# A change to a kernel

A Trainium2 kernel in raw Bass. Each change is traced through the code before it is run; then its result is given, and at the end why.

## The inputs

From the reference program:

~~~python
kernel_name = 'mk_decoder_preln_d1_seqx_r4_db1b48'
~~~

The reference program's inputs, by name, type and shape:

~~~text
x: float32 [4, 1024, 256]
ctx_1024: float32 [4, 77, 256]
L0_attn_Wq: float32 [256, 256]
L0_attn_Wk: float32 [256, 256]
L0_attn_Wv: float32 [256, 256]
L0_attn_Wo: float32 [256, 256]
L0_ffn_W_exp: float32 [256, 1024]
L0_ffn_b_exp: float32 [1024]
L0_ffn_up_weights: float32 [10, 512, 2, 2]
L0_ffn_up_bias: float32 [1024]
L0_ffn_down_weights: float32 [10, 512, 2, 2]
L0_ffn_W_con: float32 [1024, 256]
L0_ffn_b_con: float32 [256]
L0_ffn_down_bias: float32 [256]
~~~

## The kernel

This version passes the check below. Parts that the changes do not touch are left out, as marked.

~~~python
from contextlib import ExitStack
import concourse.bass as bass
from concourse import mybir
F32 = mybir.dt.float32
BF16 = mybir.dt.bfloat16
ALU = mybir.AluOpType
ACT = mybir.ActivationFunctionType
AX = mybir.AxisListType
P = 128
B, L, D = 4, 1024, 256
NH, HD = 16, 16
S = 77
HID = 1024
KD = D // P
TT = L // P
HALF = 512
# ... lines 17 to 23 stand in the diff
STACK = len(Q_PART) * HD
LN_EPS, Z_EPS = 1e-5, 1e-5
W_BLK = 28
CB = -(-L // W_BLK)
TAIL = L - (W_BLK - 1) * CB
T = S + W_BLK - 1
BIG = 1e30
N_STAGE, LOW = 10, 7
DC = D + 1
CH, GRP, RING = 13, 8, 16
PAIR, LANES = 2, 64
A_PAIRS = 5
FILL = -(-W_BLK * (T + 1) * CB // P)
def attention_steps():
    return [(g, qc, kt) for g in range(NG) for qc in range(L // HALF) for kt in range((qc + 1) * HALF // P)]
def norm_units(kind, b, gap=0):
# ... lines 40 to 46 stand in the diff
        return ([("stats", kind, b, i), ("stats", kind, b, j), ("variance",) + tiles, ("root",) + tiles],
# ... lines 48 to 54 stand in the diff
    for n, units in enumerate(parts):
        upto = len(fill) * sum(weight[:n + 1]) // sum(weight)
# ... lines 57 to 74 stand in the diff
                      + [("backward", w, t) for t in reversed(range(early))] + path(w, 0))
# ... lines 76 to 85 stand in the diff
    def steps_of(b):
        return [([("scores", b, n + 1, 0)] if n + 1 < ns else []) + ([("products", b, n - 1)] if n else [])
                + ([("scores", b, n + 1, 1)] if n + 1 < ns else []) for n in range(ns)] + [[("products", b, ns - 1)]]
# ... lines 89 to 106 stand in the diff
    plan += hidden(2, 1) + flat(woven(singles(hidden(2, 0)), ready(3))) + outs(2, 1) + outs(2, 0)
    plan += hidden(3, 0) + hidden(3, 1) + outs(3, 0) + outs(3, 1)
    return plan
ON_SCALAR = ("turn_x", "qk", "value", "turn_s", "turn_f", "dist")
ITEM_KINDS = ("context", "w_exp", "turn_x", "qk", "value", "wo", "turn_s", "dist", "coef", "chain", "up", "w1", "down", "along", "turn_f", "out")
def layer(nc, x, ctx_in, Wq, Wk, Wv, Wo, W_exp, b_exp, up_w, up_b, down_w, W_con, b_con, down_b, out):
    steps = attention_steps()
    NS = len(steps)
# ... lines 115 to 117 left out
    def span(n):
        g, qc, kt = steps[n]
        q0 = max(qc * HALF, kt * P)
        return q0, (qc + 1) * HALF - q0
    plan = make_plan()
    item_of = {u: k for k, u in enumerate(u for u in plan if u[0] in ITEM_KINDS)}
# ... lines 124 to 135 left out
    def made(*unit):
        return item_of[unit] // 2 + 1
    def bank(*unit):
        return item_of[unit] % 2
    qk_dram = nc.dram_tensor("qk_parts", (B, 2, PARTS, D, L), BF16, kind="Internal").ap()
    dist_dram = nc.dram_tensor("dist", (B, P * FILL), F32, kind="Internal").ap()
# ... lines 142 to 144 left out
    def by_row(dram, b):
        return dram[b, 0:W_BLK * (T + 1) * CB].rearrange("(w t c) -> t w c", w=W_BLK, t=T + 1)[0:S]
    with ExitStack() as ctx:
        def sb(name, shape, dt=F32):
            return ctx.enter_context(nc.sbuf_tensor(name, shape, dt))
        def sem(name):
            return ctx.enter_context(nc.semaphore(name))
        X = sb("X", [P, B, TT, D])
        CTX = sb("CTX", [S, B, D])
        CTXT = sb("CTXT", [P, B, KD, S])
        AA = sb("AA", [S, B])
        IDENT = sb("IDENT", [P, P])
        ONES = sb("ONES", [P, S])
        WOP = sb("WOP", [P, 2, D])
        BIAS = sb("BIAS", [P, D])
        BEFF = sb("BEFF", [P, HT])
# ... lines 161 to 163 left out
        W2E = sb("W2E", [P, HT, DC])
# ... lines 165 to 208 left out
        BACK = [view_back()] * B
# ... lines 210 to 222 left out
        TB = view(2 * HALF).rearrange("p (q t e) -> p q t e", q=2, e=32)
        ZERO = TB.rearrange("p q t e -> p (q t e)")[:, 0:FILL]
# ... lines 225 to 232 left out
        ROWB = W2E.rearrange("p m d -> p (m d)")[0:2 * HT, 768:768 + P]
        QUADS = MATRIX.rearrange("p m k -> p (m k)")[0:64, 0:4 * 2 * LOW * HT].rearrange("p (k u s m) -> p k u s m", k=4, u=2, s=LOW)
        PICK = W1R.rearrange("p m d -> p (m d)")[:, 0:4 * LOW * 2 * HT].rearrange("p (i u s v m) -> p i u s v m", i=2, u=2, s=LOW, v=2)
        BIT = W1R.rearrange("p m d -> p (m d)")[:, 512:512 + 2 * LOW].rearrange("p (x s) -> p x s", x=2)
        WIDEN = W1R.rearrange("p m d -> p (m d)")[0:64, 640:640 + LOW * P].rearrange("p (s q) -> p s q", s=LOW)
        CHOOSE = W2E.rearrange("p m d -> p (m d)")[:, 0:3 * 2 * P].rearrange("p (u v q) -> p u v q", u=3, v=2)
        LEVEL = [W2E.rearrange("p m d -> p (m d)")[:, 896:896 + 256], W2E.rearrange("p m d -> p (m d)")[:, 1152:1152 + 512]]
        W1E = MIXA.rearrange("p r d -> p (r d)")[:, 0:KD * HID].rearrange("p (k h) -> p k h", k=KD)
        psS = ctx.enter_context(nc.psum_tensor("psS", [P, 2, 2, HALF], F32))
        psO = ctx.enter_context(nc.psum_tensor("psO", [P, 2, HALF], F32))
# ... lines 243 to 248 stand in the diff
        s_bias_in = sem("s_bias_in")
        s_x_in = [sem(f"s_x_in{b}") for b in range(B)]
        s_ready = sem("s_ready")
        s_free = [sem("s_free_even"), sem("s_free_odd")]
# ... lines 253 to 261 left out
        s_sq = sem("s_sq")
        s_mask = sem("s_mask")
        s_av = sem("s_av")
# ... lines 265 to 271 stand in the diff
        s_upto = sem("s_upto")
        s_path = sem("s_path")
        s_dsk_in = [sem("s_dsk_even"), sem("s_dsk_odd")]
# ... lines 275 to 278 left out
        s_path_out = [[sem(f"s_path_out{b}_{i}") for i in range(2)] for b in range(B)]
        s_pt_in = [[sem(f"s_pt_in{b}_{h}") for h in range(2)] for b in range(B)]
        s_coef_in = sem("s_coef_in")
# ... lines 282 to 309 left out
        def mixed(u, st, r):
            return mix_of[(2 * r + 1,) if (u, st) == (0, LOW) else (u, st, r)] + 1
        block = ctx.enter_context(nc.Block())
        @block.sync
        def _(sp):
# ... lines 315 to 329 stand in the diff
                    dst = qk_dram[b, i].rearrange("c (m p) t -> m p c t", m=2)[m]
                    sp.dma_start(dst, QP[:, m, i]).then_inc(s_parts_out, 16)
                sp.wait_ge(s_parts_out, b * 64 + 32 * (m + 1))
            def stack_in(b, g):
                if b * NG + g >= 2:
                    sp.wait_ge(s_qk, (b * NG + g - 1) * 2 * NS // NG)
                for slot in range(len(Q_PART)):
                    rows = slice(slot * HD, (slot + 1) * HD)
# ... lines 338 to 360 stand in the diff
                for i in range(PAIR):
                    b = PAIR * w + i
                    sp.dma_start(by_step(path_dram, b)[:, g * GRP:(g + 1) * GRP], MARK[32 * i:32 * i + W_BLK, n % 2]
                                 ).then_inc(s_path_out[b][n % 2], 16)
            def path_in(b, h):
                if b < PAIR:
                    sp.wait_ge(s_ready, ready("value", B - 1, TT // 2 - 1))
                    sp.wait_ge(s_split, 8 * B)
                else:
                    sp.wait_ge(s_ready, ready("along", b - PAIR, TT // 2 - 1))
                groups = T // GRP - (early // GRP if h else 0)
                for i in range(2):
                    sp.wait_ge(s_path_out[b][i], 16 * ((groups + 1 - i) // 2))
                mid, wide = early_lane, W_BLK - 1
                if h:
                    sp.dma_start(PT[:, b % PAIR, mid * CB:wide * CB].rearrange("p (w c) -> p w c", c=CB), by_row(path_dram, b)[:, mid:wide]
                                 ).then_inc(s_pt_in[b][1], 16)
                    sp.dma_start(PT[:, b % PAIR, wide * CB:L], by_row(path_dram, b)[:, wide, 0:TAIL]).then_inc(s_pt_in[b][1], 16)
                else:
                    sp.dma_start(PT[:, b % PAIR, 0:mid * CB].rearrange("p (w c) -> p w c", c=CB), by_row(path_dram, b)[:, 0:mid]
                                 ).then_inc(s_pt_in[b][0], 16)
# ... lines 382 to 388 stand in the diff
                    if w == 0:
                        sp.wait_ge(s_dsk0, 1)
                else:
                    sp.wait_ge(s_row, w * (T + 1) + (k - 1) * CH + 1)
                for i in range(PAIR):
                    sp.dma_start(DSK[32 * i:32 * i + W_BLK, k % 2], by_step(dist_dram, PAIR * w + i)[:, k * CH:(k + 1) * CH]
                                 ).then_inc(s_dsk_in[k % 2], 16)
            early_lane = HALF // CB
            early = early_lane - early_lane % GRP
            place = {u: k for k, u in enumerate(plan)}
            first = [max(place["qk", b, 3], place["scores", b - 1, 3 * NS // NG, 0]) if b else 0 for b in range(B)]
            late = [max(place["qk", b, 7], place["scores", b - 1, NS - 1, 1]) if b else 0 for b in range(B)]
            for at_unit, u in enumerate(plan):
                kind = u[0]
                if kind == "qk" and u[2] % 4 == 3:
                    parts_out(u[1], u[2] // 4)
# ... lines 405 to 418 stand in the diff
                elif kind == "forward" and u[2] % CH == 0 and u[2] and u[2] + CH < T:
                    distances(u[1], u[2] // CH + 1)
# ... lines 421 to 424 left out
                elif kind == "out":
                    _, b, i = u
                    sp.wait_ge(s_free[bank(*u)], made(*u))
                    sp.dma_start(out[b].rearrange("(t p) d -> p t d", p=P)[:, 2 * i:2 * i + 2], OUTB[:, i % 2]).then_inc(s_out[i % 2], 16)
            for i in range(2):
                sp.wait_ge(s_out[i], 16 * B * TT // 4)
        @block.gpsimd
        def _(pool):
            n_const = [0]
            def const(ins):
                ins.then_inc(s_const, 1)
# ... lines 436 to 442 left out
            pool.wait_ge(s_const, n_const[0])
            const(pool.affine_select(out=IDENT[:], in_=IDENT[:], compare_op=ALU.not_equal, fill=1.0, base=0,
                                     pattern=[[-1, P]], channel_multiplier=1))
            for b in range(PAIR):
                lanes = slice(32 * b, 32 * b + 32)
                pool.wait_ge(s_const, n_const[0])
                const(pool.affine_select(out=START[lanes], in_=START[lanes], compare_op=ALU.is_ge, fill=0.0,
                                         base=L, pattern=[[-1, CB + 1]], channel_multiplier=-CB))
                pool.wait_ge(s_const, n_const[0])
# ... lines 452 to 464 stand in the diff
                if n < 3:
                    pool.wait_ge(s_ready, ready("coef", 1))
                elif g == 1:
                    pool.wait_ge(s_pair, mixed(0, N_STAGE - 1, HT // 2 - 1))
                if n >= 3:
                    old = chains[n - 3]
                    pool.wait_ge(s_ready, ready(*old) if old[2] < LOW - 1 else ready("chain", old[1], LOW - 1, 1))
                for v in range(2):
                    pool.tensor_copy(CHOOSE[:, n % 3, v].rearrange("p (h x l) -> p h x l", x=2, l=1 << st),
                                     IDENT[:].rearrange("p (h x l) -> p h x l", x=2, l=1 << st)[:, :, v].unsqueeze(2).to_broadcast(
                                         [P, P >> (st + 1), 2, 1 << st])).then_inc(s_choose, 1)
# ... lines 476 to 481 left out
            for u in plan:
# ... lines 483 to 485 left out
                elif kind == "base":
                    b = u[1]
                    if b:
                        for i in range(2):
                            pool.wait_ge(s_free[bank("out", b - 1, i)], max(made("out", b - 1, i), made("out", b - 1, i + 2)))
                    pool.wait_ge(s_xn, max(normal_of["ffn", b, i] for i in range(TT // 2)) + 1)
                    pool.wait_ge(s_bias, 1)
                    pool.tensor_tensor(out=XB, in0=X[:, b], in1=BIAS[:].unsqueeze(1).to_broadcast([P, TT, D]), op=ALU.add
                                       ).then_inc(s_base, 1)
# ... lines 495 to 500 stand in the diff
                        choose(n)
                elif kind == "bias":
                    for n in range(LOW - 1, LOW + 1):
                        choose(n)
                elif kind == "w1" and u[1] == 3:
                    for i in range(4):
                        pool.wait_ge(s_free[bank("w1", i)], made("w1", i))
                    pool.dma_start(W1R[:, :, 0:D], W_con.rearrange("(m p) d -> p m d", p=P)).then_inc(s_wcon_in, 16)
        @block.scalar
        def _(act):
            for u in plan:
                kind = u[0]
                if kind == "root":
                    _, what, b, t0, t1 = u
                    act.wait_ge(s_var, norm_of[u[1:]] + 1)
                    nc.scalar.activation(SD[:, t0:t1], VE[:, t0:t1], ACT.Sqrt).then_inc(s_sd, 1)
                elif kind == "turn_x":
                    _, b, i = u
                    h, k = i // 2, i % 2
                    act.wait_ge(s_ready, ready(*u))
                    nc.scalar.activation(XNT[:, k, h * HALF:(h + 1) * HALF], psW[:, bank(*u)], ACT.Copy).then_inc(s_free[bank(*u)], 1)
                elif kind == "qk":
                    _, b, i = u
                    m, s, h = i // 4, (i // 2) % 2, i % 2
# ... lines 525 to 531 stand in the diff
                elif kind == "scores":
                    _, b, n, a = u
                    q0, N = span(n)
# ... lines 535 to 539 left out
                elif kind == "value":
                    _, b, i = u
# ... lines 542 to 545 left out
                    ins.then_inc(s_free[bank(*u)], 1)
                elif kind == "turn_s":
                    _, b, i = u
# ... lines 549 to 552 left out
                    SNT, SQT = BACK[b][0:2]
                    nc.scalar.activation(SNT[:, k, h * HALF:(h + 1) * HALF], psW[:, bank(*u)], ACT.Copy)
                    nc.scalar.activation(SQT[:, k, h * HALF:(h + 1) * HALF], psW[:, bank(*u)], ACT.Square).then_inc(s_free[bank(*u)], 1)
                elif kind == "turn_f":
                    _, b, i = u
                    h, k = i // 2, i % 2
                    act.wait_ge(s_ready, ready(*u))
                    nc.scalar.activation(XFT[b % 2][:, k, h * HALF:(h + 1) * HALF], psW[:, bank(*u)], ACT.Copy).then_inc(s_free[bank(*u)], 1)
# ... lines 561 to 567 stand in the diff
                                         ).then_inc(s_free[bank(*u)], 1)
                    act.wait_ge(s_free[bank(*u)], made(*u))
                    nc.scalar.activation(DN[0:S, h * HALF:(h + 1) * HALF], DSQ[0:S, h * HALF:(h + 1) * HALF],
                                         ACT.Sqrt).then_inc(s_dn, 1)
                elif kind == "up" and u[1] % 2 == 0:
                    m = u[1]
                    act.wait_ge(s_ready, ready(*u))
                    nc.scalar.activation(W1R[:, m], psW[:, bank(*u), 0:DC], ACT.Copy, scale=weight(0, LOW, 0, 0, m // 2)).then_inc(s_part, 1)
                    nc.scalar.activation(W1R[:, m + 1], psW[:, bank(*u), 0:DC], ACT.Copy, scale=weight(0, LOW, 1, 0, m // 2)
                                         ).then_inc(s_free[bank(*u)], 1)
                elif kind == "mix":
                    _, g, st, r = u
                    a, c = pair(st, r)
                    old, new = HOME[g, st]
                    if (g, st) == (1, N_STAGE - 1):
                        act.wait_ge(s_wcon_in, 16)
                        act.wait_ge(s_ready, ready("chain", 1, LOW - 1, 1))
# ... lines 585 to 593 left out
                elif kind == "hidden":
                    _, b, h, m = u
# ... lines 596 to 600 left out
                    nc.scalar.activation(HGE[:, h, m], psS[:, (n % 4) // 2, n % 2], ACT.Gelu,
                                         bias=BEFF[:, m:m + 1]).then_inc(s_gelu, 1)
        @block.vector
        def _(dve):
            n_vec = [0]
            def vec(ins):
                ins.then_inc(s_vec, 1)
                n_vec[0] += 1
# ... lines 609 to 617 left out
            def heads_out(b, n):
                g, qc, kt = steps[n]
# ... lines 620 to 684 left out
            def mark(w, g):
                rows, r = slice(g * GRP, (g + 1) * GRP), g * GRP % RING
                n = T // GRP - 1 - g
                done = w * T // GRP + n
# ... lines 689 to 697 left out
            for u in plan:
# ... lines 699 to 713 left out
                elif kind == "stats":
                    _, what, b, i = u
# ... lines 716 to 724 left out
                elif kind == "variance":
                    _, what, b, t0, t1 = u
# ... lines 727 to 732 left out
                elif kind == "rstd":
                    _, what, b, t0, t1 = u
# ... lines 735 to 737 left out
                elif kind == "normal":
                    _, what, b, i = u
# ... lines 740 to 746 left out
                elif kind == "qk":
                    _, b, i = u
                    m, s, h = i // 4, (i // 2) % 2, i % 2
# ... lines 750 to 756 stand in the diff
                        dve.wait_ge(s_split, b * 8 + i)
                    nc.vector.scalar_tensor_tensor(out=R1, in0=psW[:, bank(*u)], scalar=0.25 if s == 0 else 1.0,
                                                   in1=part[0], op0=ALU.mult, op1=ALU.subtract).then_inc(s_free[bank(*u)], 1)
                    dve.wait_ge(s_free[bank(*u)], made(*u))
# ... lines 761 to 765 left out
                        heads_out(*u[1:])
                elif kind in ("wo", "along"):
                    _, b, i = u
# ... lines 769 to 784 stand in the diff
                        nc.vector.tensor_copy(MIXA[:, :, D], COEFH[:, 96:96 + HT]).then_inc(freed, 1)
                    else:
                        settled()
# ... lines 788 to 796 left out
                        nc.vector.tensor_tensor(out=COEFL[:].rearrange("p u s v m -> p (u s v m)"),
                                                in0=PICK[:, 0].rearrange("p u s v m -> p (u s v m)"),
                                                in1=PICK[:, 1].rearrange("p u s v m -> p (u s v m)"), op=ALU.add).then_inc(freed, 1)
                elif kind == "chain":
                    _, g, k, v = u
                    st, n = (LOW - 1 - k if g == 0 else k), 1 << k
# ... lines 803 to 807 left out
                    for x in range(nv):
                        ins = nc.vector.tensor_tensor(out=to[:, x], in0=src[:, x],
# ... lines 810 to 820 left out
                elif kind == "mix":
                    _, g, st, r = u
                    a, c = pair(st, r)
                    old, new = HOME[g, st]
                    cols = slice(0, DC if g == 0 else D)
# ... lines 826 to 828 left out
                    for o, d in enumerate((a, c)):
                        ins = nc.vector.scalar_tensor_tensor(out=new[:, d, cols], in0=old[:, c, cols], scalar=weight(g, st, o, 1, r),
# ... lines 831 to 845 left out
                elif kind == "out":
                    _, b, i = u
# ... lines 848 to 855 left out
        def _(pe):
# ... lines 857 to 859 left out
            def scores(b, n, a):
                g, qc, kt = steps[n]
# ... lines 862 to 870 left out
                ins.then_inc(s_qk, 1)
            def products(b, n):
                g, qc, kt = steps[n]
# ... lines 874 to 881 stand in the diff
                if kt == 0 and o >= 2:
                    pe.wait_ge(s_o_read, o - 1)
                for j in range(GH):
                    ins = nc.tensor.matmul(psO[32 * j:32 * j + 32, o % 2, q0 - qc * HALF:q0 - qc * HALF + N],
# ... lines 886 to 895 stand in the diff
                    if u[1] == 0:
                        pe.wait_ge(s_ctx_in, 16)
                    for k in range(KD):
                        ins = nc.tensor.transpose(W[:, k * S:(k + 1) * S], CTX[:, u[1], k * P:(k + 1) * P], IDENT[0:S, 0:S])
# ... lines 900 to 906 left out
                elif kind in ("turn_x", "turn_s", "turn_f"):
                    _, b, i = u
                    h, k = i // 2, i % 2
                    what = {"turn_x": "x", "turn_s": "student", "turn_f": "ffn"}[kind]
                    pe.wait_ge(s_xn, normal_of[what, b, 2 * h + 1] + 1)
                    for t in range(4):
                        ins = nc.tensor.transpose(W[:, t * P:(t + 1) * P], XN[:, 4 * h + t, k * P:(k + 1) * P], IDENT[:])
# ... lines 914 to 929 stand in the diff
                                                   WQKV[:, k, 2 * D:3 * D], start=k == 0, stop=k == KD - 1)
                elif kind == "scores":
                    scores(*u[1:])
                elif kind == "products":
# ... lines 934 to 941 stand in the diff
                                                   start=g == 0, stop=g == 1)
# ... lines 943 to 954 stand in the diff
                        for k in range(4):
                            n = 2 * LOW * HT
                            ins = nc.tensor.transpose(W[0:64, k * n:(k + 1) * n], RAWL[:, k], IDENT[0:n, 0:n])
# ... lines 958 to 961 left out
                    else:
                        pe.wait_ge(s_free[bank("coef", 0)], made("coef", 0))
# ... lines 964 to 966 left out
                elif kind == "chain":
                    _, g, k, v = u
                    st, n = (LOW - 1 - k if g == 0 else k), 1 << k
# ... lines 970 to 994 left out
                elif kind == "along":
                    _, b, i = u
# ... lines 997 to 1003 left out
                elif kind == "hidden":
                    _, b, h, m = u
                    n = hidden_of[b, h, m]
                    if m == 0:
                        pe.wait_ge(s_free[bank("turn_f", b, 2 * h + 1)], made("turn_f", b, 2 * h + 1))
# ... lines 1009 to 1014 left out
                elif kind == "out":
                    _, b, i = u
                    h = i // 2
                    pe.wait_ge(s_gelu, hidden_end(b, h))
                    for j in range(2):
                        c = (2 * (i % 2) + j) * P
# ... lines 1021 to 1027 stand in the diff
FROM_LEFT = [W_BLK] + list(range(W_BLK - 1)) + list(range(W_BLK, 32))
FROM_RIGHT = list(range(1, 32)) + [31]
_INS = ['x', 'ctx_1024', 'L0_attn_Wq', 'L0_attn_Wk', 'L0_attn_Wv', 'L0_attn_Wo', 'L0_ffn_W_exp', 'L0_ffn_b_exp',
        'L0_ffn_up_weights', 'L0_ffn_up_bias', 'L0_ffn_down_weights', 'L0_ffn_W_con', 'L0_ffn_b_con', 'L0_ffn_down_bias']
def kernel(**inputs):
# ... lines 1033 to 1037 left out
    for name in _INS:
        a = np.ascontiguousarray(inputs[name])
        arrays[f"in_{name}"] = a
        args.append(nc.dram_tensor(f"in_{name}", a.shape, mybir.dt.from_np(a.dtype), kind="ExternalInput").ap())
    args.append(nc.dram_tensor("out_0", (B, L, D), F32, kind="ExternalOutput").ap())
# ... lines 1043 to 1045 left out
~~~

## The check

Each version is built for the chip and then run in the instruction-level simulator with its race detector on. The run must end, and the outputs must be finite and agree with the reference within bounds. A version can fail by a data race, a semaphore race, a deadlock, NaN or inf, wrong values, a read of memory that it has not written, or a refusal by the build. The simulator fills memory that was never written with NaN and refuses most reads of bytes that still belong to an earlier tile.

## Change 1, to the kernel above

~~~diff
--- before.py
+++ after.py
@@ -17,7 +17,7 @@
 HT = HID // P
 NG = 4
 GH = NH // NG
-LEAD, SLACK, LAST = 8, 3, 9
+LEAD, LAST = 10, 8
 PARTS = 3
 Q_PART = [0, 0, 0, 1, 1, 2]
 K_PART = [0, 1, 2, 0, 1, 0]
@@ -40,7 +40,12 @@
     pause, all_tiles = [("pause",)] * gap, (kind, b, 0, TT)
     return ([("stats", kind, b, i) for i in range(TT // 2)] + [("variance",) + all_tiles] + pause + [("root",) + all_tiles] + pause
             + [("rstd",) + all_tiles] + [("normal", kind, b, i) for i in range(TT // 2)])
-def half_norms(kind, turn, b, adds, ends, first=0):
+def half_norm(kind, turn, b, h, add, end):
+    tiles = (kind, b, TT // 2 * h, TT // 2 * (h + 1))
+    i, j = 2 * h, 2 * h + 1
+    return (add + [("stats", kind, b, i), ("stats", kind, b, j), ("variance",) + tiles, ("root",) + tiles, ("rstd",) + tiles,
+                   ("normal", kind, b, i), ("normal", kind, b, j), (turn, b, i), (turn, b, j)] + end)
+def half_norms(kind, turn, b, adds, first=0):
     def part(h):
         tiles = (kind, b, TT // 2 * h, TT // 2 * (h + 1))
         i, j = 2 * h, 2 * h + 1
@@ -48,7 +53,7 @@
                 [("rstd",) + tiles, ("normal", kind, b, i), ("normal", kind, b, j), (turn, b, i), (turn, b, j)])
     (s0, n0), (s1, n1) = part(first), part(1 - first)
     a0, a1 = adds[2 * first:2 * first + 2], adds[2 - 2 * first:4 - 2 * first]
-    return a0 + s0 + a1 + n0 + s1 + ends[first] + n1 + ends[1 - first]
+    return a0 + s0 + a1 + n0 + s1 + n1
 def woven(parts, fill, weight=None):
     weight = weight or [1] * len(parts)
     out, done = [], 0
@@ -57,18 +62,39 @@
         out.append(units + fill[done:upto])
         done = upto
     return out
+HALVED = ("qk", "value", "wo", "dist")
+SIZE = dict(qk=17, value=17, wo=17, dist=34, turn_x=5, turn_s=5, turn_f=5, up=5, w1=5, down=9, chain=5, coef=9, context=2, w_exp=5,
+            mix=9, bias=4, stats=3, variance=2, root=1, rstd=1, normal=3, pause=4)
+def in_halves(units):
+    return [v for u in units for v in ([("half",) + u, u] if u[0] in HALVED else [u])]
+def spread(steps, fill, due=()):
+    due = dict(due)
+    fill = in_halves(fill)
+    size = lambda u: SIZE[u[1]] / 2 if u[0] == "half" else SIZE[u[0]] / (2 if u[0] in HALVED else 1)
+    total, done, out = sum(size(u) for u in fill), 0, []
+    left = list(fill)
+    for n, units in enumerate(steps):
+        units = list(units)
+        must = max([k + 1 for k, u in enumerate(left) if due.get(u, len(steps)) <= n], default=0)
+        while left and (must > 0 or done + size(left[0]) / 2 <= total * (n + 1) / len(steps) or n == len(steps) - 1):
+            done += size(left[0])
+            units.append(left.pop(0))
+            must -= 1
+        out.append(units)
+    return out
 def flat(parts):
     return [u for units in parts for u in units]
 def make_plan():
     ns = len(attention_steps())
-    front = lambda b, gap=2: norm_units("x", b, gap) + [("turn_x", b, i) for i in range(4)] + [("qk", b, i) for i in range(8)]
-    def back(b, gap=2):
-        return norm_units("student", b, gap) + flat([("turn_s", b, 2 * h), ("turn_s", b, 2 * h + 1), ("dist", b, h)] for h in range(2))
-    def quick_back(b):
-        return half_norms("student", "turn_s", b, wo(b), [[("dist", b, h)] for h in range(2)])
+    turns = lambda b: [("turn_x", b, i) for i in range(4)]
+    front = lambda b, gap=2: norm_units("x", b, gap) + turns(b) + [("qk", b, i) for i in range(8)]
     values = lambda b: [("value", b, i) for i in range(TT // 2)]
     both = lambda b: [("scores", b, 0, a) for a in range(2)]
     wo = lambda b: [("wo", b, i) for i in range(TT // 2)]
+    def back(b, gap=2):
+        return norm_units("student", b, gap) + flat([("turn_s", b, 2 * h), ("turn_s", b, 2 * h + 1), ("dist", b, h)] for h in range(2))
+    def half_back(b, h):
+        return half_norm("student", "turn_s", b, h, wo(b)[2 * h:2 * h + 2], [("dist", b, h)])
     early = HALF // CB - HALF // CB % GRP
     warp = lambda w: ([("warp_start", w)] + [("forward", w, t) for t in range(T)] + [("moves", w)]
                       + [("backward", w, t) for t in reversed(range(early, T))] + path(w, 1)
@@ -76,10 +102,10 @@
     path = lambda w, h: [("path", PAIR * w + i, h) for i in range(PAIR)]
     along = lambda b: [("along", b, i) for i in range(TT // 2)]
     ready = lambda b: along(b) + norm_units("ffn", b) + [("turn_f", b, i) for i in range(4)] + [("base", b)]
-    quick_ready = lambda b, first: half_norms("ffn", "turn_f", b, along(b), [[], []], first) + [("base", b)]
+    quick_ready = lambda b, first: half_norms("ffn", "turn_f", b, along(b), first) + [("base", b)]
     chain = lambda u: [("chain", u, k, 0) for k in range(1, LOW)] + [("chain", u, LOW - 1, 1)]
     pairs = lambda u, st: [("mix", u, st, r) for r in range(HT // 2)]
-    up = [("coef", i) for i in range(3)] + chain(0) + [("up", m) for m in range(HT)]
+    up = [("up", m) for m in range(HT)]
     mixes = pairs(0, 8) + pairs(0, 9) + [("bias",)]
     down = ([("w1", i) for i in range(4)] + chain(1) + pairs(1, 9) + pairs(1, 8) + pairs(1, 7)
             + [("down", i) for i in range(HT // 2)])
@@ -89,18 +115,30 @@
     hidden = lambda b, h: [("hidden", b, h, m) for m in range(HT)]
     outs = lambda b, h: [("out", b, 2 * h + i) for i in range(TT // 4)]
     singles = lambda units: [[u] for u in units]
-    plan = front(0, 0) + [("w_exp", i) for i in range(4)] + up + both(0) + values(0)
-    for b, fill in ((0, [("context", i) for i in range(B)] + front(1) + mixes + down[:11]),
-                    (1, wo(0) + front(2) + back(0) + down[11:])):
+    qc = L // HALF
+    whole, short = ns // NG, ns // NG // (qc + 1)
+    value_due = lambda b: {("value", b, i): (2 * i if i < 2 else short + 2 * i) for i in range(TT // 2)}
+    wo_due = lambda b: {("wo", b, i): whole + short - 1 if i < 2 else 2 * whole - 1 for i in range(TT // 2)}
+    side = [("qk", 0, i) for i in range(8)]
+    links = chain(0)
+    wexp = [("w_exp", i) for i in range(4)]
+    plan = norm_units("x", 0, 0) + [("bits",)] + turns(0) + [("coef", i) for i in range(3)] + side[:4]
+    plan += flat([a, c] for a, c in zip(side[4:] + values(0)[:3], links)) + values(0)[3:] + wexp + both(0)
+    for b, fill, due in ((0, up + [("context", i) for i in range(B)] + front(1) + mixes + down, {}),
+                         (1, values(1)[:2] + wo(0)[:2] + values(1)[2:] + wo(0)[2:] + front(2) + back(0), {**value_due(1), **wo_due(0)})):
         steps = steps_of(b)
-        plan += steps[0] + flat(woven(steps[1:-3], fill)) + flat(steps[-3:-1]) + both(b + 1) + steps[-1] + values(b + 1)
+        if b == 0:
+            plan += flat(spread(steps[:-3], fill)) + flat(steps[-3:-1])
+        else:
+            plan += flat(spread(steps[:-8], fill, due)) + flat(spread(steps[-8:-1], half_back(1, 0)))
+        plan += both(b + 1) + steps[-1]
     steps = steps_of(2)
-    third = (woven(steps[:LEAD], quick_back(1)) + woven(steps[LEAD:-8], front(3)) + steps[-8:-2] + [steps[-2] + both(3)] + steps[-1:]
-             + singles(values(3)))
+    head = values(2)[:2] + half_back(1, 1) + values(2)[2:]
+    third = (spread(steps[:LEAD], head, value_due(2)) + spread(steps[LEAD:-8], front(3)) + steps[-8:-2] + [steps[-2] + both(3)] + steps[-1:])
     steps = steps_of(3)
-    fourth = woven(steps[:-LAST], wo(2) + back(2))
-    plan += flat(third[:LEAD + SLACK]) + flat(woven(third[LEAD + SLACK:] + fourth, warp(0))) + flat(steps[-LAST:])
-    plan += quick_back(3) + quick_ready(0, 0)
+    fourth = spread(steps[:-LAST], values(3)[:2] + wo(2)[:2] + values(3)[2:] + wo(2)[2:] + back(2), {**value_due(3), **wo_due(2)})
+    plan += flat(third[:LEAD]) + flat(woven(third[LEAD:] + fourth, warp(0))) + flat(spread(steps[-LAST:-1], half_back(3, 0))) + steps[-1]
+    plan += half_back(3, 1) + quick_ready(0, 0)
     rest = [hidden(0, 0) + hidden(0, 1), ready(1), outs(0, 0) + outs(0, 1), hidden(1, 0) + hidden(1, 1), outs(1, 0) + outs(1, 1)]
     pieces = singles(rest[0][:HT]) + woven(singles(rest[0][HT:]), rest[1]) + singles(rest[2] + rest[3] + rest[4])
     plan += flat(woven(pieces, warp(1), [4 if piece[0][0] == "out" else 1 for piece in pieces])) + quick_ready(2, 1)
@@ -243,6 +281,7 @@
         psW = ctx.enter_context(nc.psum_tensor("psW", [P, 2, HALF], F32))
         s_const = sem("s_const")
         s_w_in = sem("s_w_in")
+        s_wo_in = sem("s_wo_in")
         s_ones = sem("s_ones")
         s_ctx_in = sem("s_ctx_in")
         s_we_in = sem("s_we_in")
@@ -265,7 +304,7 @@
         s_o_read = sem("s_o_read")
         s_ont = sem("s_ont")
         s_dn = sem("s_dn")
-        s_dist_out = [sem(f"s_dist_out{b}") for b in range(B)]
+        s_dist_out = [[sem(f"s_dist_out{b}_{h}") for h in range(2)] for b in range(B)]
         s_zero = sem("s_zero")
         s_dsk0 = sem("s_dsk0")
         s_kind = sem("s_kind")
@@ -315,15 +354,25 @@
             sp.dma_start(X[:, 0], x[0].rearrange("(t p) d -> p t d", p=P)).then_inc(s_x_in[0], 16)
             for i, w in enumerate((Wq, Wk, Wv)):
                 sp.dma_start(WQKV[:, :, i * D:(i + 1) * D], w.rearrange("(k p) n -> p k n", p=P)).then_inc(s_w_in, 16)
-            sp.dma_start(CTX[:], ctx_in.rearrange("b s d -> s b d")).then_inc(s_ctx_in, 16)
+            for u, w in enumerate((up_w, down_w)):
+                sp.dma_start(W2E.rearrange("p m d -> p (m d)")[u * LOW * HT:(u + 1) * LOW * HT, 0:256],
+                             w[0:LOW].rearrange("s (m q) o i -> (s m) (q o i)", m=HT)).then_inc(s_coef_in, 16)
+                sp.dma_start(W2E.rearrange("p m d -> p (m d)")[12 * u:12 * (u + 1), 256:768],
+                             w[LOW:N_STAGE].rearrange("s (r p) o i -> (s r) (p o i)", p=P)).then_inc(s_coef_in, 16)
+                sp.dma_start(ROWB[HT * u:HT * (u + 1)], (b_exp, up_b)[u].rearrange("(m p) -> m p", p=P)).then_inc(s_coef_in, 16)
             sp.dma_start(WE.rearrange("p u j q -> p (u j q)")[:, 0:KD * HID].rearrange("p (k h) -> p k h", k=KD),
                          W_exp.rearrange("(k p) h -> p k h", p=P)).then_inc(s_we_in, 16)
-            for j in range(GH):
-                for e in range(2):
-                    sp.dma_start(WOP[32 * j + HD * e:32 * j + HD * (e + 1)],
-                                 Wo.rearrange("(g e j d) n -> j e d g n", g=2, e=2, j=GH)[j, e]).then_inc(s_w_in, 16)
             sp.dma_start(BIAS[:], b_con.rearrange("(a n) -> a n", a=1).to_broadcast([P, D])).then_inc(s_bias_in, 16)
             sp.dma_start(BIAS2, down_b.rearrange("(a n) -> a n", a=1).to_broadcast([P, D])).then_inc(s_bias_in, 16)
+            def later_inputs():
+                sp.dma_start(CTX[:], ctx_in.rearrange("b s d -> s b d")).then_inc(s_ctx_in, 16)
+                for j in range(GH):
+                    for e in range(2):
+                        sp.dma_start(WOP[32 * j + HD * e:32 * j + HD * (e + 1)],
+                                     Wo.rearrange("(g e j d) n -> j e d g n", g=2, e=2, j=GH)[j, e]).then_inc(s_wo_in, 16)
+                sp.wait_ge(s_const, N_CONST)
+                for b in range(B):
+                    sp.dma_start(dist_dram[b].rearrange("(p n) -> p n", p=P), ZERO).then_inc(s_zero, 16)
             def parts_out(b, m):
                 for i in range(2):
                     sp.wait_ge(s_split, b * 8 + 4 * m + 2 * i + 2)
@@ -338,23 +387,16 @@
                     for i, (dst, part) in enumerate(((QST, Q_PART), (KST, K_PART))):
                         src = qk_dram[b, i, part[slot]].rearrange("(g j d) t -> g d j t", g=NG, j=GH)[g]
                         sp.dma_start(dst[rows, g % 2], src).then_inc(s_stack[g % 2], 16)
-            def dist_out(b):
-                sp.wait_ge(s_dn, b * 2 + 2)
-                if b == 0:
+            def dist_out(b, h):
+                sp.wait_ge(s_dn, b * 2 + h + 1)
+                if b == 0 and h == 0:
                     sp.wait_ge(s_zero, 16 * B)
-                wide = (W_BLK - 1) * CB
-                sp.dma_start(by_row(dist_dram, b)[:, 0:W_BLK - 1], BACK[b][3][0:S, 0:wide].rearrange("p (w c) -> p w c", w=W_BLK - 1)
-                             ).then_inc(s_dist_out[b], 16)
-                sp.dma_start(by_row(dist_dram, b)[:, W_BLK - 1, 0:TAIL], BACK[b][3][0:S, wide:L]).then_inc(s_dist_out[b], 16)
-            for u, w in enumerate((up_w, down_w)):
-                sp.dma_start(W2E.rearrange("p m d -> p (m d)")[u * LOW * HT:(u + 1) * LOW * HT, 0:256],
-                             w[0:LOW].rearrange("s (m q) o i -> (s m) (q o i)", m=HT)).then_inc(s_coef_in, 16)
-                sp.dma_start(W2E.rearrange("p m d -> p (m d)")[12 * u:12 * (u + 1), 256:768],
-                             w[LOW:N_STAGE].rearrange("s (r p) o i -> (s r) (p o i)", p=P)).then_inc(s_coef_in, 16)
-                sp.dma_start(ROWB[HT * u:HT * (u + 1)], (b_exp, up_b)[u].rearrange("(m p) -> m p", p=P)).then_inc(s_coef_in, 16)
-            sp.wait_ge(s_const, N_CONST)
-            for b in range(B):
-                sp.dma_start(dist_dram[b].rearrange("(p n) -> p n", p=P), ZERO).then_inc(s_zero, 16)
+                mid, wide = early_lane, W_BLK - 1
+                first, last = (0, mid) if h == 0 else (mid, wide)
+                sp.dma_start(by_row(dist_dram, b)[:, first:last],
+                             BACK[b][3][0:S, first * CB:last * CB].rearrange("p (w c) -> p w c", c=CB)).then_inc(s_dist_out[b][h], 16)
+                if h:
+                    sp.dma_start(by_row(dist_dram, b)[:, wide, 0:TAIL], BACK[b][3][0:S, wide * CB:L]).then_inc(s_dist_out[b][1], 16)
             def path_out(w, g):
                 n = T // GRP - 1 - g
                 sp.wait_ge(s_path, w * T // GRP + n + 1)
@@ -382,7 +424,9 @@
             def distances(w, k):
                 if k < 2:
                     for i in range(PAIR):
-                        sp.wait_ge(s_dist_out[PAIR * w + i], 32)
+                        sp.wait_ge(s_dist_out[PAIR * w + i][0], 16)
+                        if k:
+                            sp.wait_ge(s_dist_out[PAIR * w + i][1], 32)
                         if w:
                             for j in range(2):
                                 sp.wait_ge(s_path_out[i][j], 16 * ((T // GRP + 1 - j) // 2))
@@ -405,14 +449,16 @@
                     if u[1:] == (0, 3):
                         stack_in(0, 0)
                         stack_in(0, 1)
+                    if u[1:] == (0, 7):
+                        later_inputs()
                 if at_unit in first[1:]:
                     stack_in(first.index(at_unit), 0)
                 if at_unit in late[1:]:
                     stack_in(late.index(at_unit), 1)
                 if kind == "scores" and u[3] == 0 and u[2] in (NS // NG, 2 * NS // NG):
                     stack_in(u[1], u[2] * NG // NS + 1)
-                elif kind == "dist" and u[2] == 1:
-                    dist_out(u[1])
+                elif kind == "dist":
+                    dist_out(*u[1:])
                 elif kind == "warp_start":
                     for k in range(2):
                         distances(u[1], k)
@@ -452,13 +498,13 @@
                 const(pool.affine_select(out=CORNER[:], in_=CORNER[:], compare_op=ALU.not_equal, fill=0.0,
                                          base=-32 * b, pattern=[[0, 1]], channel_multiplier=1))
             assert n_const[0] == N_CONST
-            for b in range(1, B):
-                pool.wait_ge(s_x_in[b - 1], 16)
-                pool.dma_start(X[:, b], x[b].rearrange("(t p) d -> p t d", p=P)).then_inc(s_x_in[b], 16)
             for st in range(LOW):
                 pool.tensor_copy(WIDEN[:, st].rearrange("p (h x l) -> p h x l", x=2, l=1 << st),
                                  IDENT[0:64, 0:64].rearrange("p (h l) -> p h l", l=1 << st).unsqueeze(2).to_broadcast(
                                      [64, 64 >> st, 2, 1 << st])).then_inc(s_widen, 1)
+            def x_in(b):
+                pool.wait_ge(s_x_in[b - 1], 16)
+                pool.dma_start(X[:, b], x[b].rearrange("(t p) d -> p t d", p=P)).then_inc(s_x_in[b], 16)
             def choose(n):
                 _, g, k, _ = chains[n]
                 st = LOW - 1 - k if g == 0 else k
@@ -495,6 +541,8 @@
                 elif kind == "coef" and u[1] == 1:
                     for n in range(2):
                         choose(n)
+                elif kind == "value" and u[1] == 0 and u[2]:
+                    x_in(u[2])
                 elif kind == "chain" and u[3] == 0:
                     n = chain_of[u[1:3]] + 2
                     if n < len(chains) and chains[n][1] == u[1]:
@@ -525,7 +573,8 @@
                     if i == 0 and b:
                         act.wait_ge(s_parts_out, 64 * b)
                     if i == 0 and b == 3:
-                        act.wait_ge(s_dist_out[1], 32)
+                        act.wait_ge(s_dist_out[1][0], 16)
+                        act.wait_ge(s_dist_out[1][1], 32)
                     act.wait_ge(s_ready, ready(*u))
                     nc.scalar.activation(QP[:, m, s, 0, h * HALF:(h + 1) * HALF], psW[:, bank(*u)], ACT.Copy,
                                          scale=0.25 if s == 0 else 1.0).then_inc(s_part1, 1)
@@ -561,7 +610,8 @@
                 elif kind == "dist":
                     _, b, h = u
                     if b and h == 0:
-                        act.wait_ge(s_dist_out[b - 1], 32)
+                        act.wait_ge(s_dist_out[b - 1][0], 16)
+                        act.wait_ge(s_dist_out[b - 1][1], 32)
                     act.wait_ge(s_ready, ready(*u))
                     DSQ, DN = BACK[b][2:4]
                     nc.scalar.activation(DSQ[0:S, h * HALF:(h + 1) * HALF], psW[0:S, bank(*u)], ACT.Relu, bias=AA[:, b:b + 1]
@@ -750,7 +800,8 @@
                     if i == 0 and b:
                         dve.wait_ge(s_parts_out, 64 * b)
                     if i == 0 and b == 3:
-                        dve.wait_ge(s_dist_out[1], 32)
+                        dve.wait_ge(s_dist_out[1][0], 16)
+                        dve.wait_ge(s_dist_out[1][1], 32)
                     part = [QP[:, m, s, c, h * HALF:(h + 1) * HALF] for c in range(PARTS)]
                     dve.wait_ge(s_part1, b * 8 + i + 1)
                     if b or i:
@@ -769,16 +820,18 @@
                     xs = X[:, b, 2 * i:2 * i + 2]
                     nc.vector.tensor_tensor(out=xs, in0=xs, in1=got.rearrange("p (t d) -> p t d", t=2),
                                             op=ALU.add).then_inc(freed, 1)
+                elif kind == "bits":
+                    dve.wait_ge(s_const, N_CONST)
+                    for st in range(LOW):
+                        ones = IDENT[:].rearrange("k (h x l) -> k x h l", x=2, l=1 << st)
+                        for x in range(2):
+                            vec(nc.vector.tensor_reduce(BIT[:, x, st:st + 1], ones[:, x], axis=AX.XY, op=ALU.add))
                 elif kind == "w1":
                     h, k = u[1] // 2, u[1] % 2
                     nc.vector.tensor_copy(W1E[:, k, h * HALF:(h + 1) * HALF], got).then_inc(freed, 1)
                 elif kind == "coef":
                     if u[1] == 0:
                         nc.vector.tensor_copy(QUADS.rearrange("p k u s m -> p (k u s m)"), got[0:64, 0:4 * 2 * LOW * HT]).then_inc(freed, 1)
-                        for st in range(LOW):
-                            ones = IDENT[:].rearrange("k (h x l) -> k x h l", x=2, l=1 << st)
-                            for x in range(2):
-                                vec(nc.vector.tensor_reduce(BIT[:, x, st:st + 1], ones[:, x], axis=AX.XY, op=ALU.add))
                     elif u[1] == 1:
                         vec(nc.vector.tensor_copy(COEFH[:], got[:, 0:96 + 2 * HT]))
                         settled()
@@ -874,8 +927,8 @@
                 q0, N = span(n)
                 G = b * NS + n
                 o = b * NO + 2 * g + qc
-                if n == 0:
-                    pe.wait_ge(s_free[bank("value", b, TT // 2 - 1)], made("value", b, TT // 2 - 1))
+                if g == 0:
+                    pe.wait_ge(s_free[bank("value", b, kt // 2)], made("value", b, kt // 2))
                 pe.wait_ge(s_sq, 2 * G + 2)
                 if n in diag:
                     pe.wait_ge(s_mask, 2 * (b * len(diag) + diag.index(n) + 1))
@@ -886,10 +939,16 @@
                                            V1[:, kt, GH * g + j], A[:, (2 * G + j // 2) % A_PAIRS, j % 2, 0:N],
                                            start=kt == 0, stop=n in last_of)
                 ins.then_inc(s_av, 1)
+            halved = {u[1:] for u in plan if u[0] == "half"}
             for u in plan:
+                begins, ends = u not in halved, u[0] != "half"
+                if u[0] == "half":
+                    u, begins = u[1:], True
                 kind = u[0]
+                def share(n):
+                    return range(0 if begins else n // 2, n if ends else n // 2)
                 if kind in ITEM_KINDS:
-                    if item_of[u] >= 2:
+                    if item_of[u] >= 2 and begins:
                         pe.wait_ge(s_free[bank(*u)], item_of[u] // 2)
                     W = psW[:, bank(*u)]
                 if kind == "context":
@@ -914,16 +973,16 @@
                 elif kind == "qk":
                     _, b, i = u
                     m, s, h = i // 4, (i // 2) % 2, i % 2
-                    if i == 0:
+                    if i == 0 and begins:
                         pe.wait_ge(s_free[bank("turn_x", b, 3)], made("turn_x", b, 3))
                         if b == 0:
-                            pe.wait_ge(s_w_in, 16 * (3 + 2 * GH))
-                    for k in range(KD):
+                            pe.wait_ge(s_w_in, 16 * 3)
+                    for k in share(KD):
                         ins = nc.tensor.matmul(W, WQKV[:, k, s * D + m * P:s * D + (m + 1) * P],
                                                XNT[:, k, h * HALF:(h + 1) * HALF], start=k == 0, stop=k == KD - 1)
                 elif kind == "value":
                     _, b, i = u
-                    for j in range(2):
+                    for j in share(2):
                         t = 2 * i + j
                         for k in range(KD):
                             ins = nc.tensor.matmul(W[:, j * D:(j + 1) * D], XNT[:, k, t * P:(t + 1) * P],
@@ -934,8 +993,11 @@
                     products(*u[1:])
                 elif kind == "wo":
                     _, b, i = u
-                    pe.wait_ge(s_ont, 4 * b + 3 + i // 2)
-                    for j in range(2):
+                    if begins:
+                        pe.wait_ge(s_ont, 4 * b + 3 + i // 2)
+                        if b == 0:
+                            pe.wait_ge(s_wo_in, 16 * 2 * GH)
+                    for j in share(2):
                         t = 2 * i + j
                         for g in range(2):
                             ins = nc.tensor.matmul(W[:, j * D:(j + 1) * D], ONT[:, g, t * P:(t + 1) * P], WOP[:, g],
@@ -943,12 +1005,14 @@
                 elif kind == "dist":
                     _, b, h = u
                     cols = slice(h * HALF, (h + 1) * HALF)
-                    pe.wait_ge(s_free[bank("turn_s", b, 2 * h + 1)], made("turn_s", b, 2 * h + 1))
                     SNT, SQT = BACK[b][0:2]
-                    for k in range(KD):
-                        nc.tensor.matmul(W[0:S], CTXT[:, b, k], SNT[:, k, cols], start=k == 0, stop=False)
-                    for k in range(KD):
-                        ins = nc.tensor.matmul(W[0:S], ONES[:], SQT[:, k, cols], start=False, stop=k == KD - 1)
+                    if begins:
+                        pe.wait_ge(s_free[bank("turn_s", b, 2 * h + 1)], made("turn_s", b, 2 * h + 1))
+                        for k in range(KD):
+                            nc.tensor.matmul(W[0:S], CTXT[:, b, k], SNT[:, k, cols], start=k == 0, stop=False)
+                    if ends:
+                        for k in range(KD):
+                            ins = nc.tensor.matmul(W[0:S], ONES[:], SQT[:, k, cols], start=False, stop=k == KD - 1)
                 elif kind == "coef":
                     if u[1] == 0:
                         pe.wait_ge(s_coef_in, 16 * 6)
@@ -1021,7 +1085,7 @@
                         for m in range(HT):
                             ins = nc.tensor.matmul(W[:, j * D:(j + 1) * D], HGE[:, h, m, c:c + P], W2E[:, m, 0:D],
                                                    start=m == 0, stop=m == HT - 1)
-                if kind in ITEM_KINDS:
+                if kind in ITEM_KINDS and ends:
                     ins.then_inc(s_ready, 1)
 N_CONST = 5 + 1 + 2 * PAIR
 ARENA_WORDS = 29184
~~~

### Trace

1. The diff in order.
- LEAD 10, LAST 8; `half_norm`, `spread`, `in_halves` and `SIZE` are added, and `make_plan` is rewritten.
- `s_wo_in` is added; `s_dist_out` becomes one semaphore per (b, h).
- SP: coefficient loads move ahead of the W_exp load; CTX, WOP and the `ZERO` fill move into `later_inputs`; `dist_out` is split; `distances(w, 0)` waits for half 0 only.
- Pool: loads of X[1..3] move to `value` units.
- ACT and DVE: waits use both dist semaphores; BIT moves to a `bits` unit.
- PE: products wait per value tile; `half` units cover psW items.

2. Do half units break the item counts? `item_of` skips kind "half". On PE a half has begins=True, ends=False, and its full unit the opposite. `share(2)` gives range(0,1), then range(1,2). The bank wait sits in the first part and `s_ready` in the second, so each item still increments once. For dist, the CTXT matmuls (start at k=0) run first and the ONES matmuls (stop at k=1) second. `fill` is consumed in order, so only scores, products and warp units fall between the parts. Those PE matmuls write psS and psO, leaving the bank's written-bits alone. Closed.

3. Does every product find its value? There are 48 attention steps; `steps_of` returns 49 lists; whole=12, short=4. products(n-1) stands in list n, and fill is appended after a list. First trip: value 0 is due at 0, product kt=0 is in list 1. Value 1 is due at 2, product kt=2 (n=2) in list 3. Value 2 is due at 8, product kt=4 (n=8) in list 9. Value 3 is due at 10, product kt=6 in list 11; in batch 2 it is flushed at list 9. `must` counts through earlier fill, so nothing is overtaken. The wait on `("value", b, kt // 2)` names tiles 2i and 2i+1. Later g read the same tiles after g=0 has waited on all. Closed.

4. Can V1 or XNT be overwritten too early? value(b) follows `steps[-1]` of b-1 on PE. The Trainium skill's TensorE page says matmuls start and complete in program order, so value's `s_ready` follows the old products' reads. turn_x(b+1) follows all values(b) in every fill, and ACT waits its `s_ready`. Closed.

5. wo and ONT. wo(b, 0..1) waits `s_ont` for 4b+3. The last qc=0 product of g=3 is n=39, in list 40. half_back(1,0) and half_back(3,0) begin at index 41 of 49. In the other direction, ONT for the next batch first becomes due after product n=15 in list 16; wo for the first half is due at 15. The second half is due at 23, before product 23 in list 24. For batch 2, wo(1)[2:] is in the first ten lists. No engine needs a later plan unit here.

6. Is `distances(w, 0)` under-ordered? CB=37, T=104, early_lane=13, CH=13. Half 0 writes lanes 0..12, columns 0:481, inside DN[0:512]. Half 1 writes lanes 13..26 and the 25-column tail, waiting `s_dn` 2b+2. With the skewed step view implied by the T+1 row pitch, step t of lane w is row t-w. Steps 0..12 touch real rows of lanes 0..12 only. For lane 13 the address is 1352+t, which is lane 12 rows 92..104; for lane 27 it is lane 26 rows 78..90. Written rows stop at 76, so those reads hit the fill from `ZERO`. k=1 waits for both semaphores, 16 and 32. The body of `by_step` is left out; the constants match exactly.

7. Dist semaphores: half 0 has one DMA (16), half 1 has two (32). ACT dist(b,0) waits for both of b-1; ACT and DVE at qk(3,0) wait for both of batch 1. Each waiter asks for the full sum, so no partial count can pass.

8. Start-up loads. `s_w_in` now has three DMAs and PE waits 48; WOP has eight and PE waits 128 at wo(0). CTX is loaded after qk(0,7), before the context units. Pool's x_in(1) runs at value(0,1), and x_in(2), x_in(3) chain on it; stats x1 comes in batch 0's fill. Pool's choose waits at chain units look back three chains, already earlier in the plan. No cycle.

9. ZERO is the TB area, 850 of 1024 words. The fill now leaves after qk(0,7), still before the first heads_out in the plan. That alone is not an order; DVE's wait lies in left-out lines. The old DMA read the same bytes with the same asynchronous completion, and nothing printed removes its DVE ordering. SP reaches the fill without waiting on heads_out.

10. BIT is written by DVE after `s_const` reaches N_CONST, so IDENT is complete. BIT occupies W1R columns 512:526, and WIDEN starts at 640: disjoint. `settled()` after coef 1 follows these increments. `bits` is no item, so no bank changes.

11. w_exp now follows coef and chain. Could up(0) read MIXA too early? up(0) waits for item-2, w_exp(2), and up(1) for w_exp(3). With four transposed pieces, tile 0 comes from the first one or two items, so either layout appears covered. COEFH goes to column D only. Whether chain overwrites WE is in left-out lines; no printed chain operand names it.

12. Warp against values(3): `path_in(0..1)` waits ready("value", 3, 3). That value is near part 48 of 78 woven parts. path(0,1) comes after about 200 of some 212 warp units, near the end. SP does not block ahead of it.

13. A slots: before products(47) both(b+1) adds two pairs to two live ones, four of five, since products(46) has gone. Closed.

14. Forecast: no printed line yields a fault. The riskiest new access is the first DSK load with only half 0 of the distances complete; 13 lanes against CH=13 and the wait on `s_dist_out[...][0]` close it. The left-out aliases of WE and the warp buffers remain a smaller risk, most likely showing as a race.

Verdict before the run: it passes the check (chance of passing: 72 in 100).

### Result

The version passed the check. It also gave the right result on a Trainium2 chip.

## Why change 1 passed

A near version failed with a semaphore race:

~~~text
SemaphoreRace: SP (I-250) waits for semaphore $131 s_dist_out1 >= 16, which can be met by SP (I-244) (incremented it to 16) and also by SP (I-247) (incremented it to 48): on hardware the wait may pass after either.
~~~

From that version to this one:

~~~diff
--- before.py
+++ after.py
@@ -305,5 +305,5 @@
         s_ont = sem("s_ont")
         s_dn = sem("s_dn")
-        s_dist_out = [sem(f"s_dist_out{b}") for b in range(B)]
+        s_dist_out = [[sem(f"s_dist_out{b}_{h}") for h in range(2)] for b in range(B)]
         s_zero = sem("s_zero")
         s_dsk0 = sem("s_dsk0")
@@ -395,7 +395,7 @@
                 first, last = (0, mid) if h == 0 else (mid, wide)
                 sp.dma_start(by_row(dist_dram, b)[:, first:last],
-                             BACK[b][3][0:S, first * CB:last * CB].rearrange("p (w c) -> p w c", c=CB)).then_inc(s_dist_out[b], 16)
+                             BACK[b][3][0:S, first * CB:last * CB].rearrange("p (w c) -> p w c", c=CB)).then_inc(s_dist_out[b][h], 16)
                 if h:
-                    sp.dma_start(by_row(dist_dram, b)[:, wide, 0:TAIL], BACK[b][3][0:S, wide * CB:L]).then_inc(s_dist_out[b], 16)
+                    sp.dma_start(by_row(dist_dram, b)[:, wide, 0:TAIL], BACK[b][3][0:S, wide * CB:L]).then_inc(s_dist_out[b][1], 16)
             def path_out(w, g):
                 n = T // GRP - 1 - g
@@ -425,5 +425,7 @@
                 if k < 2:
                     for i in range(PAIR):
-                        sp.wait_ge(s_dist_out[PAIR * w + i], 48 if k else 16)
+                        sp.wait_ge(s_dist_out[PAIR * w + i][0], 16)
+                        if k:
+                            sp.wait_ge(s_dist_out[PAIR * w + i][1], 32)
                         if w:
                             for j in range(2):
@@ -572,5 +574,6 @@
                         act.wait_ge(s_parts_out, 64 * b)
                     if i == 0 and b == 3:
-                        act.wait_ge(s_dist_out[1], 48)
+                        act.wait_ge(s_dist_out[1][0], 16)
+                        act.wait_ge(s_dist_out[1][1], 32)
                     act.wait_ge(s_ready, ready(*u))
                     nc.scalar.activation(QP[:, m, s, 0, h * HALF:(h + 1) * HALF], psW[:, bank(*u)], ACT.Copy,
@@ -608,5 +611,6 @@
                     _, b, h = u
                     if b and h == 0:
-                        act.wait_ge(s_dist_out[b - 1], 48)
+                        act.wait_ge(s_dist_out[b - 1][0], 16)
+                        act.wait_ge(s_dist_out[b - 1][1], 32)
                     act.wait_ge(s_ready, ready(*u))
                     DSQ, DN = BACK[b][2:4]
@@ -797,5 +801,6 @@
                         dve.wait_ge(s_parts_out, 64 * b)
                     if i == 0 and b == 3:
-                        dve.wait_ge(s_dist_out[1], 48)
+                        dve.wait_ge(s_dist_out[1][0], 16)
+                        dve.wait_ge(s_dist_out[1][1], 32)
                     part = [QP[:, m, s, c, h * HALF:(h + 1) * HALF] for c in range(PARTS)]
                     dve.wait_ge(s_part1, b * 8 + i + 1)
~~~

The change splits each distance store in two and lets `distances(w, 0)` start once only half 0 has landed. The place most likely to break is the partial wait. Half 0 issues one DMA, half 1 issues two, so with one semaphore per batch the total is 48 and the value 16 could come from any of them.

The near version had exactly that: all three stores incremented `s_dist_out[b]`, and SP waited for `48 if k else 16`. The message names `s_dist_out1 >= 16`, met by I-244 (to 16) and also by I-247 (to 48). Those are likely the half-0 store and a half-1 store. The DMA skill page gives the ground: DMAs issued from one engine are not ordered in completion, and two in flight on one semaphore can fill each other's count.

Here `.then_inc(s_dist_out[b][h], 16)` gives half 0 a semaphore with a single producer, so `sp.wait_ge(s_dist_out[PAIR * w + i][0], 16)` can be met only by that store. Half 1 is waited for at 32, its full sum. The waits on ACT and DVE ask for 16 and 32 as well, so no wait takes a partial count. The early load is enough because 13 lanes of 37 columns cover CH = 13 steps.

The trace in hindsight. Step 7 decided it: every waiter asks for the full sum of its own semaphore. Step 6 supplied the reason that half 0 suffices for k = 0, though the body of `by_step` is left out and the skewed view was inferred.

Step 12 is false in "78 woven parts": `third[LEAD:]` has 49 - 10 = 39 lists and `fourth` has 49 - 8 = 41, so 80 parts are woven. Its conclusion stands, since path(0,1) still comes near the end, well after values(3).

Steps 9 and 11 rested on left-out lines (DVE's ordering against ZERO, the chain operands over WE), and step 11 guessed the transposed layout. The simulator pass settles both doubts for that checker, and the chip run gave the right result.

To carry over. When one DMA store is split and a consumer starts after the first part, check that the partial wait is on a semaphore that only that part increments, or that every other increment of it is ordered after the wait or after the increments that the wait counts, since DMAs issued from one engine need not complete in order.
